# A change to a kernel

A Trainium2 kernel in Tile. Each change is traced through the code before it is run; then its result is given, and at the end why.

## The inputs

From the reference program:

~~~python
kernel_name = 'mk_macaron_d1_jaxref_r8_b4f904'
~~~

The reference program's inputs, by name, type and shape:

~~~text
L0_attn_u: float32 [8, 512, 128]
L0_attn_WA: float32 [128, 128]
L0_attn_WB: float32 [128, 128]
L0_attn_WAf: float32 [128, 128]
L0_attn_WBf: float32 [128, 128]
L0_attn_w1: float32 [1, 128]
L0_attn_w2: float32 [1, 128]
L0_attn_b: float32 [1]
L0_attn_Wc: float32 [1, 128]
L0_ffn_centroids: float32 [64, 128]
L0_ffn_expert_biases: float32 [64]
L0_ffn_Ws_up: float32 [128, 64]
L0_ffn_Ws_down: float32 [64, 128]
L0_ffn_W_up: float32 [64, 128, 64]
L0_ffn_W_down: float32 [64, 64, 128]
~~~

## The kernel

This version passes the check below. Lines that stand in the diff are not repeated here, as marked.

~~~python
# ... lines 1 to 10 stand in the diff
P = 128
# ... lines 12 to 23 stand in the diff
    tc: tile.TileContext,
    x: bass.AP,
    wb: bass.AP,
    wbf: bass.AP,
    w1: bass.AP,
    w2: bass.AP,
    b: bass.AP,
    centroids: bass.AP,
    expert_biases: bass.AP,
    ws_up: bass.AP,
    ws_down: bass.AP,
    w_up: bass.AP,
    w_down: bass.AP,
    out: bass.AP,
):
    nc = tc.nc
    B, T, D = x.shape
    E, _, F = w_up.shape
    NT = T // P
# ... lines 43 to 48 stand in the diff
    const = ctx.enter_context(tc.tile_pool(name="const", bufs=1))
    resid = ctx.enter_context(tc.tile_pool(name="resid", bufs=1))
    norm = ctx.enter_context(tc.tile_pool(name="norm", bufs=2))
# ... lines 52 to 62 stand in the diff
    ]
    ident = const.tile([P, P], F32, name="ident")
    make_identity(nc, ident)
    minus_half = const.tile([P, NT], F32, name="minus_half")
    nc.gpsimd.memset(minus_half, -0.5)
    warm = const.tile([P, 1], F32, name="warm")
    nc.scalar.activation(warm, ident[:, 0:1], AF.Silu)
    def load_x(s, a=0, e=NT):
# ... lines 71 to 76 stand in the diff
    cent = const.tile([E, D], F32, name="cent")
    bias_bc = const.tile([P, E], F32, name="bias_bc")
    wb_sb = const.tile([D, D], F32, name="wb_sb")
    wbf_sb = const.tile([D, D], F32, name="wbf_sb")
    w12 = const.tile([P, 2, D], F32, name="w12")
    w12c = const.tile([D, 2], F32, name="w12c")
    b_bc = const.tile([P, 1], F32, name="b_bc")
    def load_up(e0, e1):
# ... lines 85 to 90 stand in the diff
            in_=w_down[e0:e1].rearrange("(q two) f d -> (two f) q d", two=2),
        )
    load_x(0, 0, NH)
    load_x(0, NH, NT)
    nc.sync.dma_start(out=cent, in_=centroids)
    for k in range(2):
        nc.sync.dma_start(out=wsl[:, k, k, :], in_=ws_up)
    load_up(0, E // 8)
    nc.sync.dma_start(out=bias_bc, in_=expert_biases.partition_broadcast(P))
    load_up(E // 8, E // 4)
    load_up(E // 4, E // 2)
    load_up(E // 2, E)
    load_x(1)
    load_down(0, E // 4)
    load_down(E // 4, E // 2)
    def load_rest():
# ... lines 107 to 113 stand in the diff
        nc.sync.dma_start(out=w12[:, 0, :], in_=w1[0].partition_broadcast(P))
        nc.sync.dma_start(out=w12[:, 1, :], in_=w2[0].partition_broadcast(P))
        with nc.allow_non_contiguous_dma(reason="two columns, once"):
# ... lines 117 to 127 stand in the diff
    mix_b = const.tile([P, D1], F32, name="mix_b")
    mix_bf = const.tile([P, D1], F32, name="mix_bf")
    half_b = const.tile([P, 1], F32, name="half_b")
# ... lines 131 to 143 stand in the diff
        rstd = small.tile([P, NT], F32, tag="rstd", name=f"rstd_{name}")
        for part in range(parts):
            js = range(part * NT // parts, (part + 1) * NT // parts)
            for j in js:
                nc.vector.bn_stats(st[:, j, :], src[:, j, :])
            for j in js:
                nc.vector.bn_aggr(mv[:, j, :], st[:, j, :])
            at = slice(js[0], js[-1] + 1)
# ... lines 152 to 159 stand in the diff
                src[:, j, :],
                mv[:, j, 0:1],
                rstd[:, j : j + 1],
                ALU.subtract,
                ALU.mult,
            )
        return u
# ... lines 167 to 198 stand in the diff
                    pfb[:, k, :],
                    lhsT=ut[:, j * P : (j + 1) * P],
                    rhs=mix_b,
                    start=True,
                    stop=False,
                )
                nc.tensor.matmul(
                    pfb[:, k, :],
                    lhsT=ut[:, j * P + 1 : (j + 1) * P + 1],
                    rhs=mix_bf,
                    start=False,
                    stop=True,
                )
            k, j, at = ((0, 0, 0), (1, NT - 1, P - 1))[half]
# ... lines 213 to 250 stand in the diff
        rows = cw_ts[i][2 * GROUP * q : 2 * GROUP * (q + 1), :].rearrange(
            "(g two) t -> two g t", two=2
        )
        for e in range(2):
            nc.sync.dma_start(
# ... lines 256 to 278 stand in the diff
                lhsT=wsl[:, k, :, :].rearrange("d a f -> d (a f)"),
                rhs=ut[:, k * H : (k + 1) * H],
                start=True,
                stop=True,
            )
        for k in range(2):
# ... lines 285 to 354 stand in the diff
    def up(n):
        i, pair = divmod(n, NP)
        ph = ps_up.tile([P, T], F32, tag="ph", name=f"ph{n}")
        w = wup[:, 2 * pair : 2 * pair + 2, :].rearrange("d e f -> d (e f)")
        nc.tensor.matmul(ph, lhsT=w, rhs=uts[i], start=True, stop=True)
        h = hid.tile([P, T], F32, tag="h", name=f"h{n}")
        nc.scalar.activation(h, ph, AF.Silu)
        hs[n] = h
    def scale(n):
        group, g = divmod(n, GROUP)
        h = hs[n]
        nc.vector.tensor_tensor(h, h, cw_tiles[group][:, g, :], ALU.mult)
        if g == GROUP - 1:
            cw_tiles.pop(group)
            if group + CW_BUFS < len(items) * NG:
                load_cw(group + CW_BUFS)
    def down(n):
        i, pair = divmod(n, NP)
        if pair == 0 and i not in ys:
            ys[i] = ps_y.tile([P, T], F32, tag="y", name=f"y{i}")
        nc.tensor.matmul(
            ys[i],
            lhsT=wdn[:, pair, :],
            rhs=hs.pop(n),
            start=pair == 0 and i % 2 == 0,
# ... lines 380 to 389 stand in the diff
                    lhsT=wsdn[rows, :],
                    rhs=shared[item][rows, :],
                    start=item > i and k == 0,
# ... lines 393 to 399 stand in the diff
                nc.vector.tensor_scalar(yt[:, H:], y[:, H:], 0.5, None, ALU.mult)
            else:
# ... lines 402 to 412 stand in the diff
                for _ in coming or ():
                    pass
            if i > 0 and pair == 1 or i == 0 and pair == FIRST:
                for _ in coming or ():
                    pass
                if i == 0:
# ... lines 419 to 425 stand in the diff
        if n >= DOWN_LAG:
            down(n - DOWN_LAG)
        if n - DOWN_LAG in later:
# ... lines 429 to 438 stand in the diff
    "L0_attn_WBf",
    "L0_attn_w1",
    "L0_attn_w2",
    "L0_attn_b",
    "L0_ffn_centroids",
    "L0_ffn_expert_biases",
    "L0_ffn_Ws_up",
    "L0_ffn_Ws_down",
    "L0_ffn_W_up",
    "L0_ffn_W_down",
]
_OUTS = [((8, 512, 128), "float32")]
def kernel(**inputs):
    import numpy as _np
    import concourse.bacc as _bacc
    import concourse.tile as _tile
    from concourse import mybir as _mybir
    from concourse.bass_utils import run_bass_kernel_spmd as _run
    nc = _bacc.Bacc("TRN2", target_bir_lowering=False, num_devices=1)
    arrays, args = {}, []
    for name in _INS:
        a = _np.ascontiguousarray(inputs[name])
        arrays[f"in_{name}_dram"] = a
        args.append(nc.dram_tensor(f"in_{name}_dram", a.shape, _mybir.dt.from_np(a.dtype), kind="ExternalInput").ap())
    for i, (shape, dtype) in enumerate(_OUTS):
        dt = _mybir.dt.from_np(_np.dtype(dtype))
        args.append(nc.dram_tensor(f"out_{i}_dram", shape, dt, kind="ExternalOutput").ap())
    with _tile.TileContext(nc) as tc:
        macaron_kernel(tc, *args)
    r = _run(nc, [arrays], core_ids=[0])
    return r.results[0]["out_0_dram"]
~~~

## The check

Each version is built for the chip and then run in the instruction-level simulator with its race detector on. The run must end, and the outputs must be finite and agree with the reference within bounds. A version can fail by a data race, a semaphore race, a deadlock, NaN or inf, wrong values, a read of memory that it has not written, or a refusal by the build. The simulator fills memory that was never written with NaN and refuses most reads of bytes that still belong to an earlier tile. Tile gives a tile its slot at its first write; tiles of one tag take their slots in the order in which the code first writes them, while other ready work may be reordered; a deadlock over slots is found when the kernel is built.

## Change 1, to the kernel above

~~~diff
--- before.py
+++ after.py
@@ -1,10 +1,13 @@
+from collections import deque
 from contextlib import ExitStack
 import concourse.bass as bass
 import concourse.tile as tile
 from concourse import mybir
+from concourse.bass_types import dram_disjoint_views
 from concourse.masks import make_identity
 from concourse._compat import with_exitstack
 F32 = mybir.dt.float32
+I32 = mybir.dt.int32
 AF = mybir.ActivationFunctionType
 ALU = mybir.AluOpType
 AX = mybir.AxisListType
@@ -12,12 +15,22 @@
 EPS_LN = 1e-5
 EPS_W = 1e-8
 LOWEST = -3.4028234663852886e38
-GROUP = 4
-SCALE_LAG = 22
-DOWN_LAG = 25
-CW_BUFS = 4
-FIRST = 14
-SHARED = (8, 16)
+GROUP = 2
+SCALE_LAG = 9
+DOWN_LAG = 11
+CW_BUFS = 3
+FIRST = 8
+SHARED = (16, 24)
+HID_BUFS = DOWN_LAG + 2
+CHUNKS = [(0, (5, 6, 7))]
+DENSE = [(0, s) for s in range(5)] + [(1, s) for s in range(8)]
+LATER_X = (5, 6, 7, 2, 3, 4)
+QUAD = 4
+UNIT_LAG = 4
+UNIT_PERIOD = 3
+POOL_RATE = 1.25
+BACK_BUFS = 7
+ADD_LAG = 4
 @with_exitstack
 def macaron_kernel(
     ctx: ExitStack,
@@ -43,6 +56,8 @@
     NP = E // 2
     NG = NP // GROUP
     D1 = D + 1
+    K = 8
+    DU = F + D
     H = T // 2
     NH = NT // 2
     assert D == P and 2 * F == P and E == F and NT == 4 and NP % GROUP == 0
@@ -52,11 +67,15 @@
     route = ctx.enter_context(tc.tile_pool(name="route", bufs=2))
     small = ctx.enter_context(tc.tile_pool(name="small", bufs=4))
     cwp = ctx.enter_context(tc.tile_pool(name="cwp", bufs=CW_BUFS))
-    hid = ctx.enter_context(tc.tile_pool(name="hid", bufs=DOWN_LAG + 3))
+    hid = ctx.enter_context(tc.tile_pool(name="hid", bufs=HID_BUFS))
+    unit = ctx.enter_context(tc.tile_pool(name="unit", bufs=2))
+    chunk = ctx.enter_context(tc.tile_pool(name="chunk", bufs=1))
+    back = ctx.enter_context(tc.tile_pool(name="back", bufs=BACK_BUFS))
     dram = ctx.enter_context(tc.tile_pool(name="dram", bufs=2, space=bass.MemoryType.DRAM))
-    ps_up = ctx.enter_context(tc.tile_pool(name="ps_up", bufs=4, space=bass.MemoryType.PSUM))
+    ps_up = ctx.enter_context(tc.tile_pool(name="ps_up", bufs=2, space=bass.MemoryType.PSUM))
     ps_y = ctx.enter_context(tc.tile_pool(name="ps_y", bufs=2, space=bass.MemoryType.PSUM))
-    ps_m = ctx.enter_context(tc.tile_pool(name="ps_m", bufs=2, space=bass.MemoryType.PSUM))
+    ps_m = ctx.enter_context(tc.tile_pool(name="ps_m", bufs=1, space=bass.MemoryType.PSUM))
+    ps_un = ctx.enter_context(tc.tile_pool(name="ps_un", bufs=2, space=bass.MemoryType.PSUM))
     ctx.enter_context(tc.manual_schedule())
     xs = [
         resid.tile([P, NT, D], F32, tag=f"x{s}", name=f"x{s}") for s in range(B)
@@ -71,6 +90,7 @@
         src = x[s].rearrange("(n p) d -> p n d", p=P)
         nc.sync.dma_start(out=xs[s][:, a:e, :], in_=src[:, a:e, :])
     wup = const.tile([P, E, F], F32, name="wup")
+    wtwice = const.tile([P, E, D], F32, name="wtwice")
     wdn = const.tile([P, NP, D], F32, name="wdn")
     wsl = const.tile([P, 2, 2, F], F32, name="wsl")
     wsdn = const.tile([P, D], F32, name="wsdn")
@@ -85,6 +105,12 @@
         nc.sync.dma_start(
             out=wup[:, e0:e1, :], in_=w_up[e0:e1].rearrange("e d f -> d e f")
         )
+    def load_twice(e0, e1):
+        for k in range(2):
+            nc.sync.dma_start(
+                out=wtwice[k * F : (k + 1) * F, e0:e1, :],
+                in_=w_down[e0:e1].rearrange("e f d -> f e d"),
+            )
     def load_down(e0, e1):
         nc.sync.dma_start(
             out=wdn[:, e0 // 2 : e1 // 2, :],
@@ -107,7 +133,7 @@
         for k in range(2):
             nc.sync.dma_start(out=wsdn[k * F : (k + 1) * F, :], in_=ws_down)
         load_down(E // 2, E)
-        for s in range(2, B):
+        for s in LATER_X:
             load_x(s)
         nc.sync.dma_start(out=wb_sb, in_=wb)
         nc.sync.dma_start(out=wbf_sb, in_=wbf)
@@ -117,11 +143,13 @@
             nc.sync.dma_start(out=w12c[:, 0:1], in_=w1.rearrange("o d -> d o"))
             nc.sync.dma_start(out=w12c[:, 1:2], in_=w2.rearrange("o d -> d o"))
         nc.sync.dma_start(out=b_bc, in_=b.partition_broadcast(P))
+        for e in range(0, E, E // 4):
+            load_twice(e, e + E // 4)
     def transposed(dst, src, rows):
-        ps = ps_m.tile([P, 512], F32, tag="m", name="turn_ps")
+        ps = ps_un.tile([P, 512], F32, tag="un", name="turn_ps")
         nc.tensor.transpose(ps[:, :rows], src, ident[:rows, :rows])
         nc.scalar.copy(dst, ps[:, :rows])
-    turn_ps = ps_m.tile([P, 512], F32, tag="m", name="cent_ps")
+    turn_ps = ps_un.tile([P, 512], F32, tag="un", name="cent_ps")
     nc.tensor.transpose(turn_ps[:, :E], cent, ident[:E, :E])
     for k in range(2):
         nc.scalar.copy(wsl[:, k, 1 - k, :], turn_ps[:, :E])
@@ -131,13 +159,42 @@
     def make_mix():
         for k, (dst, src) in enumerate(((mix_b, wb_sb), (mix_bf, wbf_sb))):
             transposed(dst[:, :D], src, D)
-            ps = ps_m.tile([P, 512], F32, tag="m", name="gate_ps")
+            ps = ps_un.tile([P, 512], F32, tag="un", name="gate_ps")
             nc.tensor.matmul(
                 ps[:, 0:1], lhsT=src, rhs=w12c[:, k : k + 1], start=True, stop=True
             )
             nc.scalar.copy(dst[:, D:D1], ps[:, 0:1])
             yield
         nc.scalar.mul(half_b, b_bc, 0.5)
+    G4 = max(len(seqs) for _, seqs in CHUNKS) * NT
+    UNITS = G4 * P * K // P + E
+    ones = const.tile([P, P], F32, name="ones")
+    nc.gpsimd.memset(ones, 1.0)
+    below = const.tile([P, P], F32, name="below")
+    nc.gpsimd.memset(below, 0.0)
+    nc.gpsimd.affine_select(
+        out=below,
+        in_=below,
+        compare_op=ALU.is_ge,
+        fill=1.0,
+        base=0,
+        pattern=[[-1, P]],
+        channel_multiplier=1,
+    )
+    upto = const.tile([E, E], F32, name="upto")
+    nc.gpsimd.tensor_tensor(upto, below[:E, :E], ident[:E, :E], ALU.add)
+    count = const.tile([E, UNITS], F32, name="count")
+    nc.gpsimd.iota(
+        count,
+        pattern=[[1, UNITS]],
+        base=0,
+        channel_multiplier=0,
+        allow_small_or_imprecise_dtypes=True,
+    )
+    first_row = const.tile([E, UNITS], F32, name="first_row")
+    nc.gpsimd.tensor_scalar(first_row, count, float(P), None, ALU.mult)
+    zeros = const.tile([P, D], F32, name="zeros")
+    nc.gpsimd.memset(zeros, 0.0)
     def stats(src, name, parts=1):
         st = small.tile([P, NT, nc.vector.BN_STATS_DIM], F32, tag="st", name=f"st_{name}")
         mv = small.tile([P, NT, nc.vector.BN_AGGR_DIM], F32, tag="mv", name=f"mv_{name}")
@@ -152,8 +209,9 @@
             nc.gpsimd.tensor_scalar(rstd[:, at], mv[:, at, 1], EPS_LN, None, ALU.add)
             nc.gpsimd.tensor_tensor(rstd[:, at], rstd[:, at], minus_half[:, at], ALU.pow)
         return mv, rstd
-    def normed(src, mv, rstd, width, name):
-        u = norm.tile([P, NT, width], F32, tag=f"u{width}", name=f"u_{name}")
+    def normed(src, mv, rstd, name, keep):
+        pool, tag = (norm, "u") if keep is None else (chunk, f"su{keep}")
+        u = pool.tile([P, NT, D1], F32, tag=tag, name=f"u_{name}")
         for j in range(NT):
             nc.vector.tensor_scalar(
                 u[:, j, :D],
@@ -167,32 +225,29 @@
     def turned(dst, src, name, parts=1):
         for part in range(parts):
             js = range(part * NT // parts, (part + 1) * NT // parts)
-            ps = ps_m.tile([P, len(js) * P], F32, tag="m", name=f"ps_{name}_{part}")
+            ps = ps_un.tile([P, len(js) * P], F32, tag="un", name=f"ps_{name}_{part}")
             for n, j in enumerate(js):
                 nc.tensor.transpose(ps[:, n * P : (n + 1) * P], src[:, j, :D], ident)
             dst(js[0] * P, (js[-1] + 1) * P, ps)
-    def mix(s):
+    def mix(s, stream, keep):
         xt = xs[s]
         mv, rstd = stats(xt, f"mix{s}")
         yield
-        u = normed(xt, mv, rstd, D1, f"mix{s}")
+        u = normed(xt, mv, rstd, f"mix{s}", keep)
         for k, j in ((0, 0), (1, NT - 1)):
-            ew = norm.tile([P, D], F32, tag="ew", name=f"ew{s}_{k}")
+            ew = norm.tile([P, D], F32, tag="ew", name=f"ew{s}_{k}", bufs=1)
             nc.vector.tensor_tensor(ew, u[:, j, :D], w12[:, k, :], ALU.mult)
             nc.vector.tensor_reduce(u[:, j, D:D1], ew, AX.X, ALU.add)
         yield
         yield
-        ut = norm.tile([P, T + 1], F32, tag="mixt", name=f"mixt{s}")
+        ut = norm.tile([P, T + 1], F32, tag=f"mix{stream}", name=f"mixt{s}", bufs=1)
         nc.gpsimd.memset(ut[:, 0:1], 0.0)
         nc.gpsimd.memset(ut[:, T : T + 1], 0.0)
         turned(lambda a, e, ps: nc.scalar.copy(ut[:, 1:T], ps[:, 1:T]), u, f"mixt{s}")
         yield
         yield
-        gam = small.tile([P, NT], F32, tag="gam", name=f"gam{s}")
-        halves = []
         for half in range(NT // 2):
-            pfb = ps_m.tile([P, 2, D1], F32, tag="m", name=f"pfb{s}_{half}")
-            halves.append(pfb)
+            pfb = ps_m.tile([P, 2, D1], F32, tag=stream, name=f"pfb{s}_{half}")
             for k in range(2):
                 j = 2 * half + k
                 nc.tensor.matmul(
@@ -213,38 +268,28 @@
             nc.vector.scalar_tensor_tensor(
                 pfb[:, k, :], u[:, j, :], ident[:, at : at + 1], pfb[:, k, :], ALU.mult, ALU.add
             )
-            nc.scalar.activation(
-                gam[:, 2 * half : 2 * half + 2],
-                pfb[:, :, D],
-                AF.Tanh,
-                bias=half_b,
-                scale=0.5,
-            )
+            gam = small.tile([P, 2], F32, tag="gam", name=f"gam{s}_{half}")
+            nc.scalar.activation(gam, pfb[:, :, D], AF.Tanh, bias=half_b, scale=0.5)
             yield
-        sg = small.tile([P, NT], F32, tag="sg", name=f"sg{s}")
-        nc.vector.tensor_scalar(sg, gam, 0.5, 0.5, ALU.mult, ALU.add)
-        rest = small.tile([P, NT], F32, tag="rest", name=f"rest{s}")
-        nc.vector.tensor_scalar(rest, gam, -0.5, 0.5, ALU.mult, ALU.add)
-        for j in range(NT):
-            nc.vector.scalar_tensor_tensor(
-                xt[:, j, :],
-                halves[j // 2][:, j % 2, :D],
-                sg[:, j : j + 1],
-                xt[:, j, :],
-                ALU.mult,
-                ALU.add,
-            )
-        yield
-        for j in range(NT):
-            nc.vector.scalar_tensor_tensor(
-                xt[:, j, :], u[:, j, :D], rest[:, j : j + 1], xt[:, j, :], ALU.mult, ALU.add
-            )
-        yield
-    items = [(layer, s) for layer in range(2) for s in range(B)]
+            sg = small.tile([P, 2], F32, tag="sg", name=f"sg{s}_{half}")
+            nc.vector.tensor_scalar(sg, gam, 0.5, 0.5, ALU.mult, ALU.add)
+            rest = small.tile([P, 2], F32, tag="rest", name=f"rest{s}_{half}")
+            nc.vector.tensor_scalar(rest, gam, -0.5, 0.5, ALU.mult, ALU.add)
+            for k in range(2):
+                j = 2 * half + k
+                nc.vector.scalar_tensor_tensor(
+                    xt[:, j, :], pfb[:, k, :D], sg[:, k : k + 1], xt[:, j, :], ALU.mult, ALU.add
+                )
+                nc.vector.scalar_tensor_tensor(
+                    xt[:, j, :], u[:, j, :D], rest[:, k : k + 1], xt[:, j, :], ALU.mult, ALU.add
+                )
+            yield
+    items = DENSE
     uts = {}
     shared = {}
     cw_ts = {}
     cw_tiles = {}
+    finished = set()
     def load_cw(g):
         i, q = divmod(g, NG)
         t = cwp.tile([P, GROUP, T], F32, tag="cw", name=f"cw{g}")
@@ -256,23 +301,27 @@
                 out=t[e * F : (e + 1) * F, :, :], in_=rows[e].partition_broadcast(F)
             )
         cw_tiles[g] = t
-    def prep(i):
-        layer, s = items[i]
+    class Item:
+        pass
+    def front(it, layer, s, name, parts=1, keep=None):
         if layer == 1:
-            yield from mix(s)
-        parts = 2 if i == 0 else 1
-        mv, rstd = stats(xs[s], f"f{i}", parts)
-        yield
-        u = normed(xs[s], mv, rstd, D, f"f{i}")
-        yield
-        yield
-        ut = norm.tile([P, T], F32, tag="ut", name=f"ut{i}")
-        turned(lambda a, e, ps: nc.scalar.copy(ut[:, a:e], ps), u, f"ft{i}", parts)
-        uts[i] = ut
-        yield
-        sl = ps_m.tile([P, 2, H], F32, tag="m", name=f"sl{i}")
-        hsh = small.tile([P, H], F32, tag="hsh", name=f"hsh{i}")
-        lg = route.tile([P, H], F32, tag="lg", name=f"lg{i}")
+            yield from mix(s, "a" if keep is None else "b", keep)
+        mv, rstd = stats(xs[s], f"f{name}", parts)
+        yield
+        u = normed(xs[s], mv, rstd, f"f{name}", keep)
+        it.u = u
+        yield
+        yield
+        tag, bufs = ("ut", 2) if keep is None else ("mixb", 1)
+        utt = norm.tile([P, T + 1], F32, tag=tag, name=f"ut{name}", bufs=bufs)
+        ut = utt[:, :T]
+        turned(lambda a, e, ps: nc.scalar.copy(ut[:, a:e], ps), u, f"ft{name}", parts)
+        it.ut = ut
+        yield
+        sl = ps_un.tile([P, 2, H], F32, tag="un", name=f"sl{name}")
+        tag, bufs = ("hsh", 4) if keep is None else ("hshb", 1)
+        hsh = small.tile([P, H], F32, tag=tag, name=f"hsh{name}", bufs=bufs)
+        lg = route.tile([P, H], F32, tag="lg", name=f"lg{name}")
         for k in range(2):
             nc.tensor.matmul(
                 sl[:, k, :],
@@ -285,70 +334,349 @@
             at, other = slice(k * F, (k + 1) * F), slice((1 - k) * F, (2 - k) * F)
             nc.vector.tensor_copy(lg[other, :], sl[other, k, :])
             nc.scalar.activation(hsh[at, :], sl[at, k, :], AF.Silu)
-        shared[i] = hsh
-        yield
-        pa = ps_m.tile([P, NT, E], F32, tag="m", name=f"pa{i}")
+        it.hsh = hsh
+        it.lg = lg
+        yield
+    def routing(it, name, half, stream, chosen=None):
+        pa = ps_m.tile([P, NT, E], F32, tag=stream, name=f"pa{name}")
         for j in range(NH):
             nc.tensor.transpose(
                 pa[:, 2 * j : 2 * j + 2, :].rearrange("p c e -> p (c e)"),
-                lg[:, j * P : (j + 1) * P],
+                it.lg[:, j * P : (j + 1) * P],
                 ident,
             )
         yield
-        biased = route.tile([P, NT, E], F32, tag="biased", name=f"biased{i}")
+        biased = route.tile([P, NT, E], F32, tag="biased", name=f"biased{name}")
         nc.vector.tensor_tensor(
             biased, pa, bias_bc.unsqueeze(1).to_broadcast([P, NT, E]), ALU.add
         )
-        sig = route.tile([P, NT, E], F32, tag="rsig", name=f"rsig{i}")
+        sig = route.tile([P, NT, E], F32, tag="rsig", name=f"rsig{name}")
         nc.scalar.activation(sig, pa, AF.Sigmoid)
-        top = route.tile([P, NT, 8], F32, tag="top", name=f"top{i}")
-        left = route.tile([P, NT, E], F32, tag="left", name=f"left{i}")
+        top = route.tile([P, NT, 8], F32, tag="top", name=f"top{name}")
+        left = route.tile([P, NT, E], F32, tag="left", name=f"left{name}")
         for j in range(NT):
             nc.vector.max(top[:, j, :], biased[:, j, :])
         yield
         for j in range(NT):
             nc.vector.match_replace(left[:, j, :], top[:, j, :], biased[:, j, :], LOWEST)
         yield
-        cw = route.tile([P, NT, E], F32, tag="cw", name=f"cwtok{i}")
-        nc.vector.tensor_tensor(left, left, biased, ALU.not_equal)
-        nc.vector.tensor_tensor(cw, sig, left, ALU.mult)
-        yield
-        tot = small.tile([P, NT], F32, tag="tot", name=f"tot{i}")
+        if chosen is None:
+            chosen = left
+        if it.cw is None:
+            it.cw = route.tile([P, NT, E], F32, tag="cw", name=f"cwtok{name}")
+        cw = it.cw
+        nc.vector.tensor_tensor(chosen, left, biased, ALU.not_equal)
+        nc.vector.tensor_tensor(cw, sig, chosen, ALU.mult)
+        yield
+        tot = small.tile([P, NT], F32, tag="tot", name=f"tot{name}")
         nc.vector.tensor_reduce(tot, cw, AX.X, ALU.add)
         nc.vector.tensor_scalar(tot, tot, EPS_W, None, ALU.add)
-        inv = small.tile([P, NT], F32, tag="inv", name=f"inv{i}")
+        inv = small.tile([P, NT], F32, tag="inv", name=f"inv{name}")
         nc.vector.reciprocal(inv, tot)
+        if half != 1.0:
+            nc.vector.tensor_scalar(inv, inv, half, None, ALU.mult)
         nc.vector.tensor_tensor(
             cw, cw, inv.unsqueeze(2).to_broadcast([P, NT, E]), ALU.mult
         )
         yield
-        yield
-        pc = ps_m.tile([P, H], F32, tag="m", name=f"pc{i}")
+    def prep(i):
+        layer, s = items[i]
+        it = Item()
+        it.cw = None
+        for _ in front(it, layer, s, i, 2 if i == 0 else 1):
+            yield
+        uts[i] = it.ut
+        shared[i] = it.hsh
+        yield from routing(it, i, 1.0, "a")
+        yield
+        pc = ps_un.tile([P, H], F32, tag="un", name=f"pc{i}")
         for j in range(NH):
             nc.tensor.transpose(
                 pc[:, j * P : (j + 1) * P],
-                cw[:, 2 * j : 2 * j + 2, :].rearrange("p c e -> p (c e)"),
+                it.cw[:, 2 * j : 2 * j + 2, :].rearrange("p c e -> p (c e)"),
                 ident,
             )
-        cw_sb = route.tile([P, H], F32, tag="cw_sb", name=f"cw_sb{i}")
+        cw_sb = route.tile([P, H], F32, tag="cw_sb", name=f"cw_sb{i}", bufs=1)
         nc.scalar.copy(cw_sb, pc)
         cw_t = dram.tile([E, T], F32, tag="cw_t", name=f"cw_t{i}")
         nc.sync.dma_start(out=cw_t[:, H:], in_=cw_sb[:E, :])
         nc.sync.dma_start(out=cw_t[:, :H], in_=cw_sb[E:, :])
         cw_ts[i] = cw_t
+    def done(layer, s, at=slice(0, NT)):
+        finished.add((layer, s))
+        if layer == 1:
+            dst = out[s].rearrange("(n p) d -> p n d", p=P)
+            nc.sync.dma_start(out=dst[:, at, :], in_=xs[s][:, at, :])
     def finish(i, yt):
         layer, s = items[i]
         parts = 2 if i == len(items) - 1 else 1
         for part in range(parts):
             js = range(part * NT // parts, (part + 1) * NT // parts)
-            po = ps_m.tile([P, len(js), D], F32, tag="m", name=f"po{i}_{part}")
+            po = ps_un.tile([P, len(js), D], F32, tag="un", name=f"po{i}_{part}")
             for n, j in enumerate(js):
                 nc.tensor.transpose(po[:, n, :], yt[:, j * P : (j + 1) * P], ident)
             at = slice(js[0], js[-1] + 1)
             nc.vector.tensor_tensor(xs[s][:, at, :], po, xs[s][:, at, :], ALU.add)
-            if layer == 1:
-                dst = out[s].rearrange("(n p) d -> p n d", p=P)
-                nc.sync.dma_start(out=dst[:, at, :], in_=xs[s][:, at, :])
+            done(layer, s, at)
+    class Chunk:
+        pass
+    pool_work = deque()
+    coming_units = deque()
+    def token_tile(r):
+        j, c = divmod(r, 2)
+        return j + (2 if c == 0 else 0)
+    def sorted_chunk(n):
+        layer, seqs = CHUNKS[n]
+        while not all(layer == 0 or (0, s) in finished for s in seqs):
+            yield
+        ch = Chunk()
+        g4 = len(seqs) * NT
+        ch.units = g4 * K + E
+        ch.rows = g4 * P * K
+        ch.seqs, ch.layer, ch.n = seqs, layer, n
+        xsort = nc.dram_tensor(f"xsort{n}", (ch.rows + P, D), F32, kind="Internal").ap()
+        ch.xsort = xsort
+        nc.sync.dma_start(out=xsort[ch.rows :, :], in_=zeros)
+        ch.ysort = nc.dram_tensor(f"ysort{n}", (ch.units * P, D), F32, kind="Internal").ap()
+        chosen = chunk.tile([P, G4, E], F32, tag="chosen", name=f"chosen{n}")
+        weight = chunk.tile([P, G4, E], F32, tag="weight", name=f"weight{n}")
+        sofar = chunk.tile([P, G4 + 1, E], F32, tag="sofar", name=f"sofar{n}")
+        us = []
+        nc.vector.tensor_scalar(sofar[:, 0, :], ones[:, :E], 0.0, None, ALU.mult)
+        for q, s in enumerate(seqs):
+            it = Item()
+            it.cw = weight[:, q * NT : (q + 1) * NT, :]
+            name = f"s{n}_{q}"
+            for _ in front(it, layer, s, name, keep=q):
+                yield
+            us.append(it.u)
+            for k in range(2):
+                rows = slice(k * F, (k + 1) * F)
+                ps = ps_un.tile([P, NH, D], F32, tag="un", name=f"sh{name}_{k}")
+                for j in range(NH):
+                    nc.tensor.matmul(
+                        ps[:, j, :],
+                        lhsT=it.hsh[rows, j * P : (j + 1) * P],
+                        rhs=wsdn[rows, :],
+                        start=True,
+                        stop=True,
+                    )
+                at = slice(k * NH, (k + 1) * NH)
+                nc.vector.scalar_tensor_tensor(
+                    xs[s][:, at, :], ps, 0.5, xs[s][:, at, :], ALU.mult, ALU.add
+                )
+            yield
+            yield from routing(it, name, 0.5, "b", chosen[:, q * NT : (q + 1) * NT, :])
+            for r in range(q * NT, (q + 1) * NT):
+                nc.vector.tensor_tensor(
+                    sofar[:, r + 1, :], sofar[:, r, :], chosen[:, r, :], ALU.add
+                )
+            yield
+        cps = ps_un.tile([P, 512], F32, tag="un", name=f"cps{n}")
+        nc.tensor.matmul(cps[:E, :P], lhsT=sofar[:, g4, :], rhs=ones, start=True, stop=True)
+        crep = chunk.tile([E, P], F32, tag="crep", name=f"crep{n}")
+        nc.scalar.copy(crep, cps[:E, :P])
+        yield
+        over = chunk.tile([E, G4], F32, tag="over", name=f"over{n}")
+        nc.vector.tensor_scalar(over[:, :g4], first_row[:, :g4], crep[:, 0:1], None, ALU.is_lt)
+        num = chunk.tile([E, 1], F32, tag="num", name=f"num{n}")
+        nc.vector.tensor_reduce(num, over[:, :g4], AX.X, ALU.add)
+        nrep = chunk.tile([E, P], F32, tag="nrep", name=f"nrep{n}")
+        nc.vector.tensor_scalar(nrep, ones[:E, :], num, float(P), ALU.mult, ALU.mult)
+        short = chunk.tile([E, 1], F32, tag="short", name=f"short{n}")
+        nc.vector.tensor_tensor(short, crep[:, 0:1], nrep[:, 0:1], ALU.subtract)
+        yield
+        eps = ps_un.tile([P, 512], F32, tag="un", name=f"eps{n}")
+        nc.tensor.matmul(eps[:E, 0:1], lhsT=upto, rhs=num, start=True, stop=True)
+        end = chunk.tile([E, 1], F32, tag="end", name=f"end{n}")
+        nc.vector.tensor_copy(end, eps[:E, 0:1])
+        behind = chunk.tile([E, UNITS], F32, tag="behind", name=f"behind{n}")
+        nc.vector.tensor_scalar(
+            behind[:, : ch.units], count[:, : ch.units], end, None, ALU.is_ge
+        )
+        yield
+        ups = ps_un.tile([P, 2, 256], F32, tag="un", name=f"ups{n}")
+        for k, lhsT in enumerate((short, ones[:E, 0:1])):
+            nc.tensor.matmul(
+                ups[0:1, k, : ch.units],
+                lhsT=lhsT,
+                rhs=behind[:, : ch.units],
+                start=True,
+                stop=True,
+            )
+        rowf = chunk.tile([1, UNITS], F32, tag="rowf", name=f"rowf{n}")
+        nc.vector.tensor_tensor(
+            rowf[:, : ch.units], ups[0:1, 0, : ch.units], first_row[0:1, : ch.units], ALU.add
+        )
+        ch.row = chunk.tile([1, UNITS], I32, tag="row", name=f"row{n}")
+        nc.vector.tensor_scalar(
+            ch.row[:, : ch.units], rowf[:, : ch.units], float(ch.rows), None, ALU.min
+        )
+        ch.expert = chunk.tile([1, UNITS], I32, tag="expert", name=f"expert{n}")
+        nc.vector.tensor_scalar(
+            ch.expert[:, : ch.units], ups[0:1, 1, : ch.units], float(E - 1), None, ALU.min
+        )
+        yield
+        ch.place = []
+        views = dram_disjoint_views(xsort, g4 * K)
+        strict = below[:E, :E].unsqueeze(1).to_broadcast([E, NT, E])
+        for q, s in enumerate(seqs):
+            at = slice(q * NT, (q + 1) * NT)
+            pos = ps_m.tile([P, 2, NT, E], F32, tag="b", name=f"pos{n}_{q}")
+            for k, lhsT in enumerate((crep, nrep)):
+                nc.tensor.matmul(
+                    pos[:, k, :, :], lhsT=below, rhs=chosen[:, at, :], start=True, stop=False
+                )
+                nc.tensor.matmul(
+                    pos[:, k, :, :], lhsT=ones, rhs=sofar[:, at, :], start=False, stop=False
+                )
+                nc.tensor.matmul(pos[:, k, :, :], lhsT=lhsT, rhs=strict, start=False, stop=True)
+            yield
+            key = chunk.tile([P, 2, NT, E], F32, tag="key", name=f"key{n}_{q}")
+            for k in range(2):
+                nc.vector.scalar_tensor_tensor(
+                    key[:, k, :, :], pos[:, k, :, :], 1.0, chosen[:, at, :], ALU.add, ALU.mult
+                )
+            yield
+            best = chunk.tile([P, 2, NT, K], F32, tag="best", name=f"best{n}_{q}")
+            for k in range(2):
+                for r in range(NT):
+                    nc.vector.max(best[:, k, r, :], key[:, k, r, :])
+                yield
+            place = chunk.tile([P, 2, NT, K], I32, tag=f"place{q}", name=f"place{n}_{q}")
+            nc.vector.tensor_scalar(place, best, -1.0, None, ALU.add)
+            share = chunk.tile([P, NT, K], F32, tag=f"share{q}", name=f"share{n}_{q}")
+            for r in range(NT):
+                for k in range(K):
+                    junk = small.tile([P, E], F32, tag="junk", name="junk", bufs=2)
+                    nc.vector.scalar_tensor_tensor(
+                        junk,
+                        key[:, 0, r, :],
+                        best[:, 0, r, k : k + 1],
+                        weight[:, q * NT + r, :],
+                        ALU.is_equal,
+                        ALU.mult,
+                        accum_out=share[:, r, k : k + 1],
+                    )
+                    if k % 4 == 3:
+                        yield
+            ch.place.append((place, share))
+            for r in range(NT):
+                for k in range(K):
+                    pool_work.append(
+                        lambda u=us[q], place=place, r=r, k=k, v=views[
+                            (q * NT + r) * K + k
+                        ]: nc.gpsimd.indirect_dma_start(
+                            out=v,
+                            out_offset=bass.IndirectOffsetOnAxis(
+                                ap=place[:, 0, r, k : k + 1], axis=0
+                            ),
+                            in_=u[:, token_tile(r), :D],
+                            in_offset=None,
+                        )
+                    )
+        pool_work.append(lambda: coming_units.append(ch))
+    def load_unit(ch, g):
+        un = Item()
+        un.ch, un.g = ch, g
+        at = slice(QUAD * g, QUAD * (g + 1))
+        _, rows = nc.values_load_multi_w_load_instructions(
+            ch.row[0:1, at],
+            engines=[mybir.EngineType.SP],
+            min_val=0,
+            max_val=ch.rows,
+            skip_runtime_bounds_check_because="the rows are at most the last one here",
+        )
+        un.x = unit.tile([P, QUAD, D], F32, tag="ux", name=f"ux{ch.n}_{g}", bufs=3)
+        for k in range(QUAD):
+            nc.sync.dma_start(out=un.x[:, k, :], in_=ch.xsort[bass.ds(rows[k], P), :])
+        return un
+    def take(un, ks):
+        if ks[0] == 0:
+            at = slice(QUAD * un.g, QUAD * (un.g + 1))
+            _, un.experts = nc.values_load_multi_w_load_instructions(
+                un.ch.expert[0:1, at],
+                engines=[mybir.EngineType.Activation],
+                min_val=0,
+                max_val=E - 1,
+                skip_runtime_bounds_check_because="the experts are at most the last one here",
+            )
+            un.w = unit.tile([P, QUAD, DU], F32, tag="uw", name=f"uw{un.ch.n}_{un.g}")
+        for k in ks:
+            e = bass.ds(un.experts[k], 1)
+            at = slice(k % 2 * F, (k % 2 + 1) * F)
+            nc.scalar.copy(un.w[:, k, :F], wup[:, e, :].rearrange("p a f -> p (a f)"))
+            nc.scalar.copy(un.w[at, k, F:], wtwice[at, e, :].rearrange("p a f -> p (a f)"))
+    def turn_unit(un):
+        ps = ps_un.tile([P, QUAD, P], F32, tag="un", name="unx")
+        for k in range(QUAD):
+            nc.tensor.transpose(ps[:, k, :], un.x[:, k, :], ident)
+        un.xt = unit.tile([P, QUAD, P], F32, tag="uxt", name=f"uxt{un.ch.n}_{un.g}")
+        nc.scalar.copy(un.xt, ps)
+    def up_unit(un):
+        ps = ps_un.tile([P, QUAD // 2, P], F32, tag="un", name="unh")
+        for k in range(QUAD):
+            q, half = divmod(k, 2)
+            nc.tensor.matmul(
+                ps[half * F : (half + 1) * F, q, :],
+                lhsT=un.w[:, k, :F],
+                rhs=un.xt[:, k, :],
+                start=True,
+                stop=True,
+            )
+        un.h = unit.tile([P, QUAD // 2, P], F32, tag="uh", name=f"uh{un.ch.n}_{un.g}")
+        nc.scalar.activation(un.h, ps, AF.Silu)
+    def down_unit(un):
+        two = [ps_un.tile([P, QUAD // 2, D], F32, tag="un", name="uny") for _ in range(2)]
+        for k in range(QUAD):
+            q, half = divmod(k, 2)
+            rows = slice(half * F, (half + 1) * F)
+            nc.tensor.matmul(
+                two[half][:, q, :],
+                lhsT=un.h[rows, q, :],
+                rhs=un.w[rows, k, F:],
+                start=True,
+                stop=True,
+            )
+        un.y = unit.tile([P, QUAD // 2, 2, D], F32, tag="uy", name=f"uy{un.ch.n}_{un.g}")
+        nc.scalar.copy(un.y[:, :, 0, :], two[0])
+        nc.vector.tensor_copy(un.y[:, :, 1, :], two[1])
+    def store_unit(un):
+        dst = un.ch.ysort.rearrange("(u p) d -> p u d", p=P)
+        nc.sync.dma_start(
+            out=dst[:, QUAD * un.g : QUAD * (un.g + 1), :],
+            in_=un.y.rearrange("p q a d -> p (q a) d"),
+        )
+        un.ch.stored += 1
+        if un.ch.stored == un.ch.units // QUAD:
+            combine(un.ch)
+    sums = deque()
+    def combine(ch):
+        for q, s in enumerate(ch.seqs):
+            place, share = ch.place[q]
+            for r in range(NT):
+                for k in range(K):
+                    pool_work.append(
+                        lambda s=s, r=r, k=k, place=place, share=share: gather(
+                            ch, s, r, k, place, share
+                        )
+                    )
+    def gather(ch, s, r, k, place, share):
+        t = back.tile([P, D], F32, tag="back", name="back")
+        nc.gpsimd.indirect_dma_start(
+            out=t,
+            out_offset=None,
+            in_=ch.ysort,
+            in_offset=bass.IndirectOffsetOnAxis(ap=place[:, 1, r, k : k + 1], axis=0),
+        )
+        def add():
+            j = token_tile(r)
+            nc.vector.scalar_tensor_tensor(
+                xs[s][:, j, :], t, share[:, r, k : k + 1], xs[s][:, j, :], ALU.mult, ALU.add
+            )
+            if k == K - 1 and r == NT - 1:
+                done(ch.layer, s)
+        sums.append((step + ADD_LAG, add))
     hs = {}
     ys = {}
     later = {}
@@ -380,10 +708,11 @@
             stop=pair == NP - 1,
         )
         if i % 2 == 0 and pair in SHARED:
-            if i + 1 not in ys:
+            last = i + 1 == len(items)
+            if not last and i + 1 not in ys:
                 ys[i + 1] = ps_y.tile([P, T], F32, tag="y", name=f"y{i + 1}")
             k = SHARED.index(pair)
-            for at, item in sorted(((k, i), (1 - k, i + 1))):
+            for at, item in sorted([(k, i)] + ([] if last else [(1 - k, i + 1)])):
                 rows = slice(at * F, (at + 1) * F)
                 nc.tensor.matmul(
                     ys[item][:, at * H : (at + 1) * H],
@@ -393,7 +722,7 @@
                     stop=False,
                 )
         if pair == NP - 1:
-            yt = norm.tile([P, T], F32, tag="yt", name=f"yt{i}")
+            yt = norm.tile([P, T], F32, tag="yt", name=f"yt{i}", bufs=1)
             y = ys.pop(i)
             if i == len(items) - 1:
                 nc.scalar.mul(yt[:, :H], y[:, :H], 0.5)
@@ -402,11 +731,56 @@
                 nc.scalar.mul(yt, y, 0.5)
             later[n + 2] = lambda: finish(i, yt)
     total = len(items) * NP
+    def beside():
+        for n in range(len(CHUNKS)):
+            yield from sorted_chunk(n)
+    def unit_stages(un):
+        return [
+            (UNIT_LAG, lambda: take(un, range(0, 2))),
+            (UNIT_LAG, lambda: turn_unit(un)),
+            (UNIT_LAG + 1, lambda: take(un, range(2, QUAD))),
+            (UNIT_LAG + 1, lambda: up_unit(un)),
+            (UNIT_LAG + 2, lambda: down_unit(un)),
+            (UNIT_LAG + 3, lambda: store_unit(un)),
+        ]
+    step = 0
+    running = []
+    credit = 0.0
+    next_unit = 0
+    current = None
+    def background():
+        nonlocal credit, next_unit, current
+        if prepping[0] is not None and next(prepping[0], prepping) is prepping:
+            prepping[0] = None
+        while sums and sums[0][0] <= step:
+            sums.popleft()[1]()
+        running.sort(key=lambda x: (x[0], x[1]))
+        while running and running[0][0] <= step:
+            running.pop(0)[2]()
+        if current is None and coming_units:
+            current = coming_units.popleft()
+            current.g = current.stored = 0
+            next_unit = step + 1
+        if current is not None and step >= next_unit:
+            un = load_unit(current, current.g)
+            for at, what in unit_stages(un):
+                running.append((step + at, len(running) + 100 * step, what))
+            current.g += 1
+            if current.g == current.units // QUAD:
+                current = None
+            next_unit = step + UNIT_PERIOD
+        credit = min(credit + POOL_RATE, 4.0)
+        while pool_work and credit >= 1.0:
+            pool_work.popleft()()
+            credit -= 1.0
+    prepping = [None]
     coming = prep(0)
     while 0 not in shared:
         next(coming)
     mixing = make_mix()
+    n = -1
     for n in range(total + DOWN_LAG):
+        step = n
         i, pair = divmod(n, NP)
         if n < total:
             if pair == 0 and i > 0:
@@ -419,7 +793,13 @@
                     for g in range(CW_BUFS):
                         load_cw(g)
                     load_rest()
+                    prepping[0] = beside()
                 coming = prep(i + 1) if i + 1 < len(items) else None
+                if i + 1 < len(items):
+                    layer, s = items[i + 1]
+                    while layer == 1 and (0, s) not in finished:
+                        step += 1
+                        background()
             up(n)
         if 0 <= n - SCALE_LAG < total:
             scale(n - SCALE_LAG)
@@ -429,10 +809,14 @@
             later.pop(n - DOWN_LAG)()
         if coming is not None and n < total:
             next(coming, None)
-        if i == 2 and n < total:
+        if i == 1 and n < total:
             next(mixing, None)
+        background()
     for k in sorted(later):
         later[k]()
+    while prepping[0] or pool_work or running or current or coming_units or sums:
+        step += 1
+        background()
 _INS = [
     "L0_attn_u",
     "L0_attn_WB",
~~~

### Trace

1. The diff in order.
   - Constants: GROUP 2, lags 9/11, CW_BUFS 3, FIRST 8. Sequences 5–7 of layer 0 move to a sorted path (CHUNKS); DENSE holds 13 items.
   - Pools: `unit`, `chunk`, `back`; PSUM becomes ps_up 2, ps_y 2, ps_m one buffer for tags "a" and "b", ps_un 2.
   - Constant tiles `wtwice`, `ones`, `below`, `upto`, `count`, `first_row`, `zeros`.
   - `mix` works per half; `prep` splits into `front` and `routing`.
   - `sorted_chunk` adds DRAM xsort/ysort and indirect scatters; unit functions, `combine`, `gather`.
   - A lone last item in `down`; `background` driven each step.

2. PSUM: 2+2+(1+1)+2 = 8 banks. Among the largest tiles are pos [P,2,4,64] and ups [P,2,256], each 2048 B; pfb is 1032 B. All fit one bank.

3. SBUF is near the limit, so in bytes with 32 B rounding.
   - const: ident 512, two small 64, wup 16384, wtwice 32768, wdn 16384, wsl 1024, wsdn 512, cent 512, bias 256, wb/wbf 1024, w12 1024, two small 64, mix 1088, half_b 32, ones/below/upto 1280, count/first_row 1280, zeros 512 = 74720.
   - resid 16384; norm 15040; route 11520; small 6912; cwp 12288; hid 13·2048 = 26624.
   - unit 6144+6144+4096+2048+4096 = 22528.
   - chunk: su 6240, chosen/weight 6144, sofar 3328, crep/nrep 1024, four small 160, behind/rowf/row/expert 2560, key 2048, best 256, place 768, share 384 = 22912.
   - back 3584.
   
   Total 212512. The Trainium skill's SBUF page gives about 208 KiB usable, 212992 B. It fits by a few hundred bytes on the printed tiles.

4. Can two streams starve a shared tag? `down_unit` takes both ps_un slots. Every other "un" tile (such as sl, cps, eps, ups, pc, po, turn_ps) is allocated, written and read with no `yield` between. Route tiles have two buffers for two streams (but cw_sb, which only the dense stream uses, has one), each stream finishing its own tile before its next. No stall.

5. Pipeline lags. h(n) lives until down(n-11), so 12 are live against 13. `load_cw` for group 0 comes at n=8, and scale(0) at n=9. Group 16 is loaded by scale(27) at n=36, after prep(1) was drained at n=32. SHARED pair 16 executes at n=32i+27; prep(i+1) starts at pair 1 and needs 15 advances in layer 1. It is in time.

6. Unit slots: ux loads at 0, 3, 6, 9 and is turned at 4, with three buffers. uw is taken at 4 and used at 6; the next take is at 7. Both hold.

7. `back` has 7 slots and adds lag 4 steps. With saturated credit 4.0, issues are 4,1,1,1 = 7 live; on the fifth step the first four adds run before the pool loop. Any four-step window issues at most 4+3·1.25 = 7.75, so 7. But the spin `step += 1` for an unfinished sequence is followed by `step = n`, moving step backward and delaying adds. Does it spin?

8. Count for sequence 5. `beside` starts at n=8. Each sequence yields 5+1+5+1 = 12, three make 36, the counting part 4, and each placement 12. Scatter work for q=0 is queued on call 53, n=60; q=1 at 72; q=2 at 84. Issued by 60+m is 4+floor(1.25m), so item 97 comes at m=75, n=135. Current is set at 136, first unit load 137, fortieth 254, store 261. Then 32 gathers end at m=23, n=284; the last add runs at 288. Item 10 = (1,5) is asked for at i=9, pair 1, n=289. One step to spare, no spin. Sequence 6 finishes about 313 against 321, sequence 7 at 339 against 353.

9. Sorted positions. `below[p,j]` is 1 for j>p, so as lhsT it counts earlier partitions; `ones` with `sofar[r]` counts earlier tiles; crep with `strict` adds earlier experts. Positions rise with expert index for both packed and padded forms, so the two `max` results line up by k. Each token has exactly eight chosen, as match_replace removes eight values. 12·128·8 = 12288 packed rows are therefore all written.

10. Unit rows: `end` from `upto` is inclusive; row = 128u + sum of `short` over finished experts, capped at 12288. Reads of 128 rows then end at 12416, the size, whose last 128 are stored from `zeros`. Experts cap at 63. Partial units read the next expert's rows, whose results are never gathered. Maximum units per expert 12 match `first_row[:, :12]`. Units 160 cover 96+64. ysort: 40 stores of four units write every row before `combine`.

11. Ordering in DRAM: scatters go through 96 `dram_disjoint_views`, index (q·4+r)·8+k up to 95, and truly target distinct rows. `coming_units.append(ch)` is queued after all scatters, so the loads are traced after the writes on the same tensor. Whether reads of the base wait on every view rests on the helper's tracking, which the printed lines do not show; its purpose matches this use.

12. Engine legality: GpSimd touches only SBUF. VectorE reads at most one PSUM tensor in each new operation (ups with first_row, pos with chosen, ps with xs). `down_unit` row tiles at partitions 0 and 64 write separate banks; the PSUM page says that different row tiles cannot access one bank at the same time. `up_unit` halves land in different quadrants and nothing accumulates across starts. `un.w[at, k, F:]` writes only one half, and down reads exactly `un.w[rows, k, F:]` of that half.

13. Values: lg's c=0 rows hold the second token half, and `token_tile` returns j+2 for them. Routing uses half 0.5 for share, shared output is scaled 0.5, matching yt's 0.5. The lone last item gets (0,i) and (1,i) shared parts with start False after pair 0 started its bank. pfb half 0 is consumed before half 1 takes slot "a".

14. Nothing followed to a failure. The riskiest access is the dynamic xsort load after the disjoint scatters, closed by the queue position of `coming_units.append(ch)` and the zero tail rows. The narrow margins, a few hundred bytes and 7 slots, hold. The forecast is a pass, with residual doubt on view tracking and build limits.

Verdict before the run: it passes the check (chance of passing: 75 in 100).

### Result

The version passed the check. It also gave the right result on a Trainium2 chip.

## Why change 1 passed

A near version deadlocked:

~~~text
DeadlockException: Deadlock detected!
Tile uts0_0_374 (needed by I-380, InstTensorCopy from kernel.py::331) is waiting for a slot of tag 'ut' of pool 'norm' (bufs=2); all of that tag's slots are held by ut0_185, ut1_367.
Tile cw5_430 (needed by I-431, InstDMACopy from kernel.py::314) is waiting for a slot of tag 'cw' of pool 'cwp' (bufs=3); all of that tag's slots are held by cw2_275, cw3_357, cw4_386.
If the tiles on a line above must be live at the same time, raise bufs= for their tag or give some of them another tag.
  line 862, in kernel: with _tile.TileContext(nc) as tc:
~~~

From that version to this one (the hunks that bear on the fault; 19 others are left out):

~~~diff
--- before.py
+++ after.py
@@ -226,20 +226,20 @@
         for part in range(parts):
             js = range(part * NT // parts, (part + 1) * NT // parts)
-            ps = ps_m.tile([P, len(js) * P], F32, tag="m", name=f"ps_{name}_{part}")
+            ps = ps_un.tile([P, len(js) * P], F32, tag="un", name=f"ps_{name}_{part}")
             for n, j in enumerate(js):
                 nc.tensor.transpose(ps[:, n * P : (n + 1) * P], src[:, j, :D], ident)
             dst(js[0] * P, (js[-1] + 1) * P, ps)
-    def mix(s):
+    def mix(s, stream, keep):
         xt = xs[s]
         mv, rstd = stats(xt, f"mix{s}")
         yield
-        u = normed(xt, mv, rstd, f"mix{s}")
+        u = normed(xt, mv, rstd, f"mix{s}", keep)
         for k, j in ((0, 0), (1, NT - 1)):
-            ew = norm.tile([P, D], F32, tag="ew", name=f"ew{s}_{k}")
+            ew = norm.tile([P, D], F32, tag="ew", name=f"ew{s}_{k}", bufs=1)
             nc.vector.tensor_tensor(ew, u[:, j, :D], w12[:, k, :], ALU.mult)
             nc.vector.tensor_reduce(u[:, j, D:D1], ew, AX.X, ALU.add)
         yield
         yield
-        ut = norm.tile([P, T + 1], F32, tag="ut", name=f"mixt{s}")
+        ut = norm.tile([P, T + 1], F32, tag=f"mix{stream}", name=f"mixt{s}", bufs=1)
         nc.gpsimd.memset(ut[:, 0:1], 0.0)
         nc.gpsimd.memset(ut[:, T : T + 1], 0.0)
@@ -327,11 +313,13 @@
         yield
         yield
-        utt = norm.tile([P, T + 1], F32, tag="ut", name=f"ut{name}")
+        tag, bufs = ("ut", 2) if keep is None else ("mixb", 1)
+        utt = norm.tile([P, T + 1], F32, tag=tag, name=f"ut{name}", bufs=bufs)
         ut = utt[:, :T]
         turned(lambda a, e, ps: nc.scalar.copy(ut[:, a:e], ps), u, f"ft{name}", parts)
         it.ut = ut
         yield
-        sl = ps_m.tile([P, 2, H], F32, tag="m", name=f"sl{name}")
-        hsh = small.tile([P, H], F32, tag="hsh", name=f"hsh{name}")
+        sl = ps_un.tile([P, 2, H], F32, tag="un", name=f"sl{name}")
+        tag, bufs = ("hsh", 4) if keep is None else ("hshb", 1)
+        hsh = small.tile([P, H], F32, tag=tag, name=f"hsh{name}", bufs=bufs)
         lg = route.tile([P, H], F32, tag="lg", name=f"lg{name}")
         for k in range(2):
~~~

The easiest place to break is the turned-activation slot, now that `prep` and `sorted_chunk` run interleaved.

In the near version `front` allocated `utt` under tag "ut" for both streams, with two slots. By the printed yields, `prep(1)` and the sorted stream both start at n=8, and each reaches `utt` on its fourth advance, at n=11, prep first. `ut0` is still read by `up(n)` through n=31, and `up` first reads `ut1` at n=32. The sorted stream's `uts0_0` is then a third tile. Its writer I-380 waits for `ut0`, whose remaining `up` matmuls are coded later. Their `AF.Silu` evacuations share the copy's ScalarE queue, likely the closing edge. The message names exactly `ut0_185` and `ut1_367` as holders; the "cw" line is likely a consequence.

Here `tag, bufs = ("ut", 2) if keep is None else ("mixb", 1)` gives the sorted stream its own slot. That tile's last readers are the `sl` matmuls one advance later, so one buffer suffices. `mix` likewise moves `mixt` to `f"mix{stream}"`.

The deciding rule, that a tile waits until a slot of its tag is released, comes from the message. The near version never reached a chip.

The trace in hindsight. Step 4 asked the right question, whether two streams starve a shared tag, but tested "un" and the route tiles. Tag "ut", where the near version stuck, was only summed in step 3, so the real risk stayed unclosed.

Recounted and correct: 212512 B, with a few hundred bytes spare; 12 live `h` tiles of 13; 7 `back` slots; n=135, 254, 261, 288 against 289.

Step 5 misnames the last reader of `h(n)`: it is `down(n)`, which runs at step n+11, not `down(n-11)`; its count of 12 stands.

Step 12 is false in "GpSimd touches only SBUF": `nc.gpsimd.indirect_dma_start` also writes `xsort` and reads `ysort`, in DRAM. Its compute operands are in SBUF.

Step 11 rested on a guess about `dram_disjoint_views`. The simulator pass settles that for the race detector, and the build settles the SBUF fit; the correct chip result is one run.

To carry over. When a second interleaved stream reuses a helper that allocates tiles, count for every tag in that helper the tiles still awaiting later-coded readers against its bufs, SBUF tags as well as PSUM ones.
